# Two cross-attention layers, a gated feed-forward and a routed expert layer

A Trainium2 kernel in raw Bass, and a series of changes to it. Each change is traced through the code, then its result is given.

The kernel walks a list of units, in which PE fills PSUM banks and the scalar and vector engines read them, ordered by one `_filled` semaphore per kind and one `_read_` semaphore per kind and reading engine. In layer 0, `s0` multiplies bf16 stacks of split queries and keys in `r_k`; rows 48 and 49 add the negative maximum through ones in `k_stack`. In the second attention, `s1` multiplies `kb` (the same `r_k` bytes) and `mem_k_sb` by `qa`; row 64 holds ones against `nmt1`. The sync engine loads and stores by DMA, and gpsimd writes constants, inverse roots, split remainders, biases and squares. Waits on named semaphores order these, and gpsimd also waits for its own completions through `pool_step`.

## The inputs

The reference program's inputs, by name, type and shape:

~~~text
x: float32 [4, 256, 128]
ctx_1024: float32 [4, 256, 128]
L0_xattn_Wq: float32 [128, 128]
L0_xattn_bq: float32 [128]
L0_xattn_Wk: float32 [128, 128]
L0_xattn_bk: float32 [128]
L0_xattn_Wv: float32 [128, 128]
L0_xattn_bv: float32 [128]
L0_xattn_Wo: float32 [128, 128]
L0_xattn_bo: float32 [128]
L0_ffn_gate_w1: float32 [128, 128]
L0_ffn_gate_b1: float32 [128]
L0_ffn_gate_w2: float32 [8, 128]
L0_ffn_gate_b2: float32 [8]
L0_ffn_W1: float32 [512, 128]
L0_ffn_b1: float32 [512]
L0_ffn_W2: float32 [128, 512]
L0_ffn_b2: float32 [128]
L0_ffn_TW1: float32 [8, 512, 128]
L0_ffn_Tb1: float32 [8, 512]
L0_ffn_TW2: float32 [8, 128, 512]
L0_ffn_Tb2: float32 [8, 128]
L1_xattn_wq_w: float32 [128, 1024]
L1_xattn_wq_b: float32 [1024]
L1_xattn_wk_w: float32 [128, 1024]
L1_xattn_wk_b: float32 [1024]
L1_xattn_wv_w: float32 [128, 1024]
L1_xattn_wv_b: float32 [1024]
L1_xattn_mk: float32 [1, 128, 1024]
L1_xattn_mv: float32 [1, 128, 1024]
L1_xattn_wo_w: float32 [1024, 128]
L1_xattn_wo_b: float32 [128]
L1_ffn_Wr: float32 [128, 8]
L1_ffn_router_bias: float32 [8]
L1_ffn_Wg: float32 [4, 128, 64]
L1_ffn_Wu: float32 [4, 128, 64]
L1_ffn_Wd: float32 [4, 64, 128]
L1_ffn_conv_w: float32 [4, 1, 128]
L1_ffn_conv_b: float32 [128]
~~~

## The kernel

This version passes the check below. Parts that the changes do not touch are left out, as marked.

~~~python
from contextlib import ExitStack
import numpy as np
import concourse.bass as bass
from concourse import mybir
F32 = mybir.dt.float32
BF16 = mybir.dt.bfloat16
ALU = mybir.AluOpType
ACT = mybir.ActivationFunctionType
AX = mybir.AxisListType
P = 128
B, S, D = 4, 256, 128
T = B * S
NT = T // P
TB = S // P
H = 16
DK0 = D // H
DK1 = 64
MEM = 128
KT1 = (S + MEM) // P
E, F = 8, 512
J = P // E
FC = F // P
EM, EI = 4, 64
KC = 4
EPS = 1e-5
QPART = (0, 1, 0, 1, 0, 2)
KPART = (0, 0, 1, 1, 2, 0)
ST0 = len(QPART) * DK0
ST0X = ST0 + 2
PACK = {}
def _pack(name, *widths):
    at = 0
    for key, w in widths:
        PACK[key] = (name, at, w)
        at += w
    return at
N_EARLY = _pack("early", ("wk0", D), ("wv0", D), ("wq0", D), ("ident", P), ("bk0", 1), ("bq0", 1),
                ("gb1", 1), ("gb2", 1), ("b1", FC), ("bq1", H // 2), ("bk1", H // 2), ("convw", KC))
N_LATE = _pack("late", ("wo0", 4 * D), ("den_pick", 4 * H), ("den_spread", 4 * P), ("gw1", D), ("gw2", P),
               ("delta", J), ("w1", F), ("w2", FC * D), ("tb1", F), ("tb2", D), ("wgu", 2 * EM * EI),
               ("wd", 2 * D), ("wr", E), ("before", E * E))
ROWS = {}
_at = 0
for _k, _w in (("bv0", D), ("bo0", D), ("b2", D), ("bo1", D), ("convb", D), ("rb", E), ("bv1", H * DK1)):
    ROWS[_k] = (_at, _w)
    _at += _w
N_ROWS = _at
def schedule():
    units = []
    ring = [0]
    def small(kind, key, readers, banks=(0, 1)):
        units.append((kind, key, (banks[ring[0] % len(banks)],), readers))
        ring[0] += 1
# ... lines 54 to 120 left out
    for h in range(H):
        for qt in range(TB):
            small("a1", (0, h, qt), "v", wide)
    small("t1", (0,), "v", wide)
# ... lines 125 to 161 left out
def xattn_ffn_kernel(nc, x, ctx_t, early, late, rows, tw1, tw2, wq1, wk1, wv1, wo1, mem_k, mem_v, out):
# ... lines 163 to 171 left out
    with ExitStack() as ctx:
        def sb(name, shape, dt=F32):
            return ctx.enter_context(nc.sbuf_tensor(name, shape, dt))
        sems = {}
        def sem(name):
            if name not in sems:
                sems[name] = ctx.enter_context(nc.semaphore(name))
            return sems[name]
        psum = ctx.enter_context(nc.psum_tensor("psum", [P, 8, 512], F32))
        r_q = sb("r_q", [P, 2 * H * S])
        r_k = sb("r_k", [P, 2 * H * S])
        r_p = sb("r_p", [P, 4096])
        r_w = sb("r_w", [P, 6144])
        r_o = sb("r_o", [P, 4096])
        r_v = sb("r_v", [P, NT * H * DK1])
        tw_sb = [r_q[:, i * 4096:(i + 1) * 4096] for i in range(2)]
        qa = [r_q[:, i * H * S:(i + 1) * H * S].rearrange("p (h s) -> p h s", h=H) for i in range(2)]
        kb = [r_k[:, i * H * S:(i + 1) * H * S].rearrange("p (h s) -> p h s", h=H) for i in range(2)]
        half_k = H * S // 2
        stack = [r_k[:, i * half_k:(i + 1) * half_k].bitcast(BF16).rearrange("p (h s) -> p h s", h=H)
                 for i in range(4)]
        q_stack, k_stack = stack[:2], stack[2:]
        p0 = r_p[:, :].rearrange("p (n j k s) -> p n j k s", n=4, j=2, k=2)
        p1 = r_p[:, 0:4 * KT1 * S].rearrange("p (n k s) -> p n k s", n=4, k=KT1)
        mw1 = r_p[:, 0:B * F].rearrange("p (b f) -> p b f", b=B)
        mw2 = r_p[:, B * F:2 * B * F].rearrange("p (c b h) -> p c b h", c=FC, b=B)
        qk_f = [r_w[:, i * T:(i + 1) * T] for i in range(2)]
        rest = r_w[:, 2 * T:3 * T]
        part = [[r_w[:, 3 * T + (3 * i + n) * T // 2:3 * T + (3 * i + n + 1) * T // 2].bitcast(BF16)
                 for n in range(3)] for i in range(2)]
        wq1_sb, wk1_sb, wv1_sb, wo1_sb = (r_w[:, i * 1024:(i + 1) * 1024] for i in range(4))
        mem_k_sb = r_w[:, 4096:4096 + H * MEM].rearrange("p (h m) -> p h m", h=H)
        u0 = [r_o[:, i * 1024:(i + 1) * 1024] for i in range(2)]
        un0 = r_o[:, 2048:3072]
        ct1 = [r_o[:, i * 2048:(i + 1) * 2048].rearrange("p (c s) -> p c s", c=H // 2) for i in range(2)]
        ff_u = [r_o[:, i * 1024:(i + 1) * 1024] for i in range(2)]
        ff_y = [r_o[:, (2 + i) * 1024:(3 + i) * 1024] for i in range(2)]
        mem_v_sb = r_p[:, 4 * KT1 * S:4 * KT1 * S + H * DK1]
        v0 = r_v[:, 0:NT * H * 32].rearrange("p (t h e) -> p t h e", t=NT, h=H)
        v1 = r_v[:, :].rearrange("p (t n) -> p t n", t=NT)
        hid = [r_p[:, i * 256:(i + 1) * 256] for i in range(2)]
        hidt = [r_p[:, 512 + i * 256:512 + (i + 1) * 256] for i in range(2)]
        gu_t = [r_p[:, 1024 + i * 256:1024 + (i + 1) * 256] for i in range(2)]
        gu_w = [r_p[:, 1536 + i * 256:1536 + (i + 1) * 256] for i in range(2)]
        conv = r_p[:, 2560:2560 + T]
        ctx_sb = sb("ctx_sb", [P, T])
        early_sb = sb("early_sb", [P, N_EARLY])
        late_sb = sb("late_sb", [P, N_LATE])
        rows_sb = sb("rows_sb", [P, N_ROWS])
        xs = [sb("x0_sb", [P, NT, D]), sb("x1_sb", [P, NT, D]), sb("x2_sb", [P, NT, D])]
        xs.append(xs[0])
        xb = xs
        xn = sb("xn", [P, NT, D])
        xt = sb("xt", [P, T])
        stats = sb("stats", [P, NT, 6])
        mv = sb("mv", [P, NT, 2])
        veps = sb("veps", [P, NT])
        rstd = sb("rstd", [P, NT])
        minus_half = sb("minus_half", [P, NT])
        neg_max = sb("neg_max", [P, 2, TB, H])
        nm_rest = sb("nm_rest", [P, TB, H])
        nm_part = sb("nm_part", [P, TB, 2 * H], BF16)
        ident_bf = sb("ident_bf", [P, P], BF16)
        nmt0 = sb("nmt0", [2 * H, S], BF16)
        nmt1 = sb("nmt1", [H, S])
        rden1 = sb("rden1", [P, 2, S])
        rden0 = rden1[0:H, 0, :]
        ones64 = sb("ones64", [P, DK1])
        hsum = sb("hsum", [P, B])
        gate_relu = [r_p[:, b * S:(b + 1) * S] for b in range(B)]
        gcol = sb("gcol", [P, B])
        gdiag = sb("gdiag", [P, B, J])
        gwide = sb("gwide", [P, B, P])
        mb1 = sb("mb1", [P, FC, B])
        router = r_o[:, 2 * NT * E * E:2 * NT * E * E + 4 * NT * E].rearrange("p (n t e) -> p n t e", n=4, t=NT)
        cmp_gt, cmp_eq = (r_o[:, i * NT * E * E:(i + 1) * NT * E * E].rearrange("p (t i j) -> p t i j", t=NT, i=E)
                          for i in range(2))
        rank = sb("rank", [P, NT, E])
        cw_sum = sb("cw_sum", [P, 2, NT])
        stay = sb("stay", [P, NT])
        def pk(key, p=P):
            name, at, w = PACK[key]
            return (early_sb if name == "early" else late_sb)[0:p, at:at + w]
        def row(key):
            at, w = ROWS[key]
            return rows_sb[:, at:at + w]
        ident = pk("ident")
        scratch = nc.dram_tensor("parts_dram", [2, 3, P, T], BF16).ap()
        def ready(eng, kind, *key):
            n, banks = index[kind, key]
            eng.wait_ge(sem(kind + "_filled"), n)
            return banks[0]
        def bank(n, cols=slice(0, 512), parts_=slice(0, P)):
            return psum[parts_, n, cols]
        x_tiles = x.rearrange("(t p) d -> p t d", p=P)
        out_tiles = out.rearrange("(t p) d -> p t d", p=P)
        block = ctx.enter_context(nc.Block())
        @block.sync
        def _(sp):
            sp.dma_start(xs[0][:, :, :], x_tiles).then_inc(sem("x_loaded"), 16)
            sp.dma_start(ctx_sb[:, :], ctx_t).then_inc(sem("ctx_loaded"), 16)
            sp.dma_start(early_sb[:, :], early).then_inc(sem("early_loaded"), 16)
            sp.dma_start(rows_sb[:, :], rows.broadcast_to([P, N_ROWS])).then_inc(sem("rows_loaded"), 16)
            sp.dma_start(late_sb[:, :], late).then_inc(sem("late_loaded"), 16)
            for i in (1, 0):
                for n in range(3):
                    sp.wait_ge(sem(f"part{n}_ready"), 2 - i)
                    sp.dma_start(scratch[i, n], part[i][n]).then_inc(sem("parts_stored"), 16)
            sp.wait_ge(sem("parts_stored"), 6 * 16)
            sp.wait_ge(sem("stack_ones"), 2)
            def load_stacks(b):
                if b >= 2:
                    sp.wait_ge(sem("s0_filled"), index["s0", (b - 2, H // 2 - 1)][0])
                for i, to, of in ((1, k_stack[b % 2], KPART), (0, q_stack[b % 2], QPART)):
                    for g, n in enumerate(of):
                        src = scratch[i, n].rearrange("(h d) t -> d h t", d=DK0)[:, :, b * S:(b + 1) * S]
                        sp.dma_start(to[g * DK0:(g + 1) * DK0], src).then_inc(sem(f"stack_loaded{b % 2}"), 16)
            load_stacks(0)
            load_stacks(1)
            sp.dma_start(tw_sb[0], tw1).then_inc(sem("tw_loaded"), 16)
            sp.dma_start(tw_sb[1], tw2).then_inc(sem("tw_loaded"), 16)
            for w, to in ((wq1, wq1_sb), (wk1, wk1_sb), (wv1, wv1_sb), (wo1, wo1_sb)):
                sp.dma_start(to, w).then_inc(sem("w1_loaded"), 16)
            sp.dma_start(mem_k_sb[0:DK1], mem_k).then_inc(sem("w1_loaded"), 16)
            for b in range(B):
                sp.wait_ge(sem("t0_read_v"), b + 1)
                for n in range(2):
                    sp.dma_start(q_stack[b % 2][ST0 + n:ST0 + n + 1],
                                 nmt0[n * H:(n + 1) * H, :]).then_inc(sem("max0_stored"), 16)
                if b + 2 < B:
                    load_stacks(b + 2)
            sp.wait_ge(sem("y1_filled"), B)
            sp.dma_start(mem_v_sb, mem_v).then_inc(sem("memv_loaded"), 16)
            for b in range(B):
                sp.wait_ge(sem("t1_read_v"), b + 1)
                sp.dma_start(qa[b % 2][DK1:DK1 + 1], nmt1[:, :]).then_inc(sem("max1_stored"), 16)
            for t in range(NT):
                sp.wait_ge(sem("f3_read_v"), t + 1)
                sp.dma_start(out_tiles[:, t, :], xs[1][:, t, :]).then_inc(sem("out_stored"), 16)
            sp.wait_ge(sem("out_stored"), 16 * NT)
        @block.tensor
        def _(pe):
            def matmul(o, w, m, start=True, stop=True):
                return nc.tensor.matmul(o, w, m, start=start, stop=stop, skip_group_check=True)
            def k0(o, half):
                if half == 0:
                    pe.wait_ge(sem("ctx_loaded"), 16)
                    pe.wait_ge(sem("early_loaded"), 16)
                return matmul(bank(o), pk("wk0"), ctx_sb[:, half * 512:(half + 1) * 512])
            def v0_(o, half):
                for t in range(4):
                    at = half * 512 + t * P
                    mm = matmul(bank(o, slice(t * P, (t + 1) * P)), ctx_sb[:, at:at + P], pk("wv0"))
                return mm
            def transposes(layer, o, half):
                for b in range(2):
                    pe.wait_ge(sem("xn_ready"), layer * B + half * 2 + b + 1)
                    for t in range(TB):
                        n = b * TB + t
                        mm = nc.tensor.transpose(bank(o, slice(n * P, (n + 1) * P)), xn[:, half * 4 + n, :], ident)
                return mm
            def q0(o, half):
                pe.wait_ge(sem("xt0_read_a"), half + 1)
                return matmul(bank(o), pk("wq0"), xt[:, half * 512:(half + 1) * 512])
            def a0(o, b, u):
                if u == 0:
                    pe.wait_ge(sem(f"stack_loaded{b % 2}"), 12 * 16 * (b // 2 + 1))
                hp, qt = u // 2, u % 2
                for j in range(2):
                    h = 2 * hp + j
                    mm = matmul(bank(o, slice(j * S, (j + 1) * S)),
                                q_stack[b % 2][0:ST0, h, qt * P:(qt + 1) * P], k_stack[b % 2][0:ST0, h, :])
                return mm
            def t0(o, b):
                pe.wait_ge(sem("nm_part_ready"), b + 1)
                pe.wait_ge(sem("ident_ready"), 1)
                for qt in range(TB):
                    mm = nc.tensor.transpose(bank(o, slice(0, P), slice(0, 2 * H)).bitcast(BF16)[:, qt * P:(qt + 1) * P],
                                             nm_part[:, qt, :], ident_bf[:, :])
                return mm
            def s0(o, b, hp):
                if hp == 0:
                    pe.wait_ge(sem("max0_stored"), 2 * 16 * (b + 1))
                for j in range(2):
                    h = 2 * hp + j
                    for kt in range(TB):
                        mm = matmul(bank(o + j, slice(kt * S, (kt + 1) * S)),
                                    k_stack[b % 2][:, h, kt * P:(kt + 1) * P], q_stack[b % 2][:, h, :])
                return mm
            def o0(o, b, g):
                if b == 0 and g == 0:
                    pe.wait_ge(sem("v0_read_v"), 2)
                pe.wait_ge(sem("s0_read_a"), 8 * b + 2 * g + 2)
                for kt in range(TB):
                    for j in range(4):
                        pair = 8 * b + 2 * g + j // 2
                        mm = matmul(bank(o, slice(0, S), slice(32 * j, 32 * j + 32)),
                                    v0[:, b * TB + kt, 4 * g + j, :], p0[:, pair % 4, j % 2, kt, :],
                                    start=(kt == 0), stop=(kt == TB - 1))
                return mm
            def d0(o, b):
                if b == 0:
                    pe.wait_ge(sem("late_loaded"), 16)
                pe.wait_ge(sem("o0_read_a"), 4 * b + 4)
                for g in range(4):
                    mm = matmul(bank(o, slice(0, S), slice(0, H)), pk("den_pick")[:, g * H:(g + 1) * H],
                                u0[b % 2][:, g * S:(g + 1) * S], start=(g == 0), stop=(g == 3))
                return mm
            def e0(o, b, half):
                pe.wait_ge(sem("d0_read_v"), b + 1)
                for j in range(2):
                    g = 2 * half + j
                    mm = matmul(bank(o, slice(j * S, (j + 1) * S)), pk("den_spread", H)[:, g * P:(g + 1) * P],
                                rden0)
                return mm
            def w0(o, b):
                pe.wait_ge(sem("e0_read_v"), 2 * b + 2)
                for t in range(TB):
                    for g in range(4):
                        mm = matmul(bank(o, slice(t * P, (t + 1) * P)),
                                    un0[:, g * S + t * P:g * S + (t + 1) * P], pk("wo0")[:, g * D:(g + 1) * D],
                                    start=(g == 0), stop=(g == 3))
                return mm
            def v1_(o, t, half):
                if t == 0 and half == 0:
                    pe.wait_ge(sem("w1_loaded"), 5 * 16)
                return matmul(bank(o), ctx_sb[:, t * P:(t + 1) * P], wv1_sb[:, half * 512:(half + 1) * 512])
            def k1(o, b, c):
                return matmul(bank(o, slice(0, S)), wk1_sb[:, c * P:(c + 1) * P], ctx_sb[:, b * S:(b + 1) * S])
            def g1(o, half):
                pe.wait_ge(sem("xt1_read_a"), half + 1)
                return matmul(bank(o), pk("gw1"), xt[:, half * 512:(half + 1) * 512])
            def gc(o):
                pe.wait_ge(sem("g1_read_a"), 2)
                return matmul(bank(o, slice(0, B)), pk("gw2"), hsum[:, :])
            def mb(o):
                pe.wait_ge(sem("gc_read_v"), 1)
                for c in range(FC):
                    mm = matmul(bank(o, slice(c * B, (c + 1) * B)), pk("tb1")[:, c * P:(c + 1) * P], gcol[:, :])
                return mm
            def merge(i, o, k):
                if i == 0 and k == 0:
                    pe.wait_ge(sem("tw_loaded"), 2 * 16)
                    pe.wait_ge(sem("gdiag_ready"), 1)
                for n in range(8):
                    at = (k * 8 + n) * P if i == 0 else (n * FC + k) * P
                    mm = matmul(bank(o, slice(n * B * J, (n + 1) * B * J)), tw_sb[i][:, at:at + P],
                                gdiag[:, :, :].rearrange("p b j -> p (b j)"))
                return mm
            def u1(o, b, c2):
                if b == 0 and c2 == 0:
                    pe.wait_ge(sem("m1_read_v"), 4)
                for j in range(2):
                    c = 2 * c2 + j
                    mm = matmul(bank(o, slice(j * S, (j + 1) * S)), mw1[:, b, c * P:(c + 1) * P],
                                xt[:, b * S:(b + 1) * S])
                return mm
            def y1(o, b):
                if b == 0:
                    pe.wait_ge(sem("m2_read_v"), 4)
                pe.wait_ge(sem("ffy_ready"), b + 1)
                for t in range(TB):
                    for c in range(FC):
                        matmul(bank(o, slice(t * P, (t + 1) * P)), ff_y[b % 2][:, c * S + t * P:c * S + (t + 1) * P],
                               mw2[:, c, b, :], start=(c == 0), stop=False)
                    mm = matmul(bank(o, slice(t * P, (t + 1) * P)), gwide[:, b, :], pk("tb2"), start=False)
                return mm
            def q1(o, b, c):
                if b == 0 and c == 0:
                    pe.wait_ge(sem("xt2_read_a"), 2)
                return matmul(bank(o, slice(0, S)), wq1_sb[:, c * P:(c + 1) * P], xt[:, b * S:(b + 1) * S])
            def tops(ap):
                return ap.bitcast(BF16)[:, 1::2]
            def a1(o, b, h, qt):
                qn, kn = index["q1", (b, h // 2)][0], index["k1", (b, h // 2)][0]
                for who in ("a" if h % 2 == 0 else "v"):
                    pe.wait_ge(sem("q1_read_" + who), qn)
                    pe.wait_ge(sem("k1_read_" + who), kn)
                w = tops(qa[b % 2][0:DK1, h, qt * P:(qt + 1) * P])
                matmul(bank(o, slice(0, S)), w, tops(kb[b % 2][0:DK1, h, :]))
                return matmul(bank(o, slice(S, S + MEM)), w, tops(mem_k_sb[0:DK1, h, :]))
            def t1(o, b):
                pe.wait_ge(sem("a1_read_v"), H * TB * (b + 1))
                for qt in range(TB):
                    mm = nc.tensor.transpose(bank(o, slice(qt * P, (qt + 1) * P), slice(0, H)),
                                             neg_max[:, b % 2, qt, :], ident)
                return mm
            def s1(o, b, h):
                if h == 0:
                    pe.wait_ge(sem("max1_stored"), 16 * (b + 1))
                    pe.wait_ge(sem("kb_ones"), 2)
                for kt in range(KT1):
                    w = kb[b % 2][:, h, kt * P:(kt + 1) * P] if kt < TB else mem_k_sb[:, h, :]
                    mm = matmul(bank(o + kt // 2, slice((kt % 2) * S, (kt % 2 + 1) * S)), w,
                                qa[b % 2][:, h, :])
                return mm
            def o1(o, b, hp):
                pe.wait_ge(sem("s1_read_a"), H * b + 2 * hp + 2)
                if b == 0 and hp == 0:
                    pe.wait_ge(sem("memv_loaded"), 16)
                    pe.wait_ge(sem("ones64_ready"), 1)
                for den in range(2):
                    for kt in range(KT1):
                        for j in range(2):
                            h = 2 * hp + j
                            if den:
                                w = ones64[:, :]
                            elif kt < TB:
                                w = v1[:, b * TB + kt, h * DK1:(h + 1) * DK1]
                            else:
                                w = mem_v_sb[:, h * DK1:(h + 1) * DK1]
                            mm = matmul(bank(o, slice(den * S, (den + 1) * S), slice(j * DK1, (j + 1) * DK1)), w,
                                        p1[:, (H * b + h) % 4, kt, :], start=(kt == 0), stop=(kt == KT1 - 1))
                return mm
            def w1(o, b):
                pe.wait_ge(sem("o1_read_v"), (H // 2) * (b + 1))
                for t in range(TB):
                    for c in range(H // 2):
                        mm = matmul(bank(o, slice(t * P, (t + 1) * P)), ct1[b % 2][:, c, t * P:(t + 1) * P],
                                    wo1_sb[:, c * D:(c + 1) * D], start=(c == 0), stop=(c == H // 2 - 1))
                return mm
            def rt(o):
                pe.wait_ge(sem("xt3_read_a"), 2)
                for t in range(NT):
                    mm = matmul(bank(o, slice(t * E, (t + 1) * E)), xt[:, t * P:(t + 1) * P], pk("wr"))
                return mm
            def gu(o, t):
                return matmul(bank(o), xt[:, t * P:(t + 1) * P], pk("wgu"))
            def ht(o, t):
                pe.wait_ge(sem("hid_ready"), t + 1)
                for c in range(2):
                    mm = nc.tensor.transpose(bank(o, slice(c * P, (c + 1) * P)), hid[t % 2][:, c * P:(c + 1) * P],
                                             ident)
                return mm
            def f3(o, t):
                pe.wait_ge(sem("ht_read_a"), t + 1)
                if t == 0:
                    pe.wait_ge(sem("conv_ready"), 1)
                for c in range(2):
                    matmul(bank(o, slice(0, D)), hidt[t % 2][:, c * P:(c + 1) * P], pk("wd")[:, c * D:(c + 1) * D],
                           start=(c == 0), stop=False)
                return matmul(bank(o, slice(0, D)), conv[:, t * P:(t + 1) * P], ident, start=False)
# ... lines 514 to 528 left out
        def _(act):
            def done(ins, kind):
                return ins.then_inc(sem(kind + "_read_a"), 1)
            hsum_n = 0
            for kind, key, banks, readers in units:
# ... lines 534 to 536 left out
                if kind in ("k0", "q0"):
                    i, half = (1 if kind == "k0" else 0), key[0]
                    done(nc.scalar.activation(qk_f[i][:, half * 512:(half + 1) * 512], bank(o), ACT.Identity,
                                              bias=pk("bk0" if i else "bq0")), kind)
                elif kind in ("xt0", "xt1", "xt2", "xt3"):
                    layer, half = int(kind[2]), key[0]
# ... lines 543 to 550 left out
                elif kind == "s0":
                    b, hp = key
                    pair = 8 * b + hp
                    if pair >= 4:
                        act.wait_ge(sem("o0_filled"), (pair - 4) // 2 + 1)
                    ins = nc.scalar.activation(p0[:, pair % 4].rearrange("p j k s -> p (j k s)"),
                                               psum[:, o:o + 2, :].rearrange("p a n -> p (a n)"), ACT.Exp,
                                               scale=float(DK0) ** -0.5)
                    ins.then_inc(sem("s0_read_a"), 1)
                elif kind == "o0":
                    b, g = key
                    if b >= 2 and g == 0:
                        act.wait_ge(sem("e0_read_v"), 2 * (b - 2) + 2)
                        act.wait_ge(sem("d0_filled"), b - 1)
                    nc.scalar.activation(u0[b % 2][:, g * S:(g + 1) * S], bank(o, slice(0, S)),
                                         ACT.Copy).then_inc(sem("o0_read_a"), 1)
                elif kind == "g1":
                    act.wait_ge(sem("o0_filled"), 4 * B)
                    for j in range(2):
                        b = 2 * key[0] + j
                        ins = nc.scalar.activation(gate_relu[b], bank(o, slice(j * S, (j + 1) * S)), ACT.Relu,
                                                   bias=pk("gb1"), accum_out=hsum[:, b:b + 1])
                    done(ins, kind)
                elif kind in ("k1", "q1"):
                    b, c = key
                    if kind == "k1" and b == 0 and c == 0:
                        act.wait_ge(sem("s0_filled"), 8 * B)
                    if kind == "q1" and b == 0 and c == 0:
                        act.wait_ge(sem("m2_filled"), 4)
                    if b >= 2:
                        act.wait_ge(sem("s1_filled"), index["s1", (b - 2, 2 * c)][0])
                    to = (kb if kind == "k1" else qa)[b % 2]
                    done(nc.scalar.activation(to[0:DK1, 2 * c, :], bank(o, slice(0, S), slice(0, DK1)), ACT.Identity,
                                              bias=pk("bk1" if kind == "k1" else "bq1")[0:DK1, c:c + 1]), kind)
                elif kind == "u1":
                    b, c2 = key
                    if b == 0 and c2 == 0:
                        act.wait_ge(sem("mb_read_v"), 1)
                        act.wait_ge(sem("w0_filled"), B)
                    if b >= 2 and c2 == 0:
                        act.wait_ge(sem("ffy_ready"), b - 1)
# ... lines 592 to 600 left out
                elif kind == "s1":
# ... lines 602 to 607 left out
                    nc.scalar.activation(p1[:, n % 4].rearrange("p k s -> p (k s)"),
                                         psum[:, o:o + 2, :].rearrange("p a n -> p (a n)")[:, 0:KT1 * S], ACT.Exp,
                                         scale=float(DK1) ** -0.5).then_inc(sem("s1_read_a"), 1)
                elif kind == "rt":
                    nc.scalar.activation(router[:, 0].rearrange("p t e -> p (t e)"), bank(o, slice(0, NT * E)),
                                         ACT.Tanh, scale=0.5).then_inc(sem("rt_read_a"), 1)
                elif kind == "gu":
                    t = key[0]
                    if t == 0:
                        act.wait_ge(sem("o1_filled"), B * H // 2)
                    if t >= 2:
                        act.wait_ge(sem("gu_read_v"), t - 1)
                    nc.scalar.activation(gu_t[t % 2], bank(o, slice(0, 256)), ACT.Tanh,
                                         scale=0.5).then_inc(sem("gu_read_a"), 1)
                elif kind == "ht":
                    t = key[0]
                    if t >= 2:
                        act.wait_ge(sem("f3_filled"), t - 1)
                    nc.scalar.activation(hidt[t % 2], bank(o, slice(0, 256)), ACT.Copy).then_inc(sem("ht_read_a"), 1)
        @block.gpsimd
        def _(pool):
            steps = [0]
            def then(ins):
                steps[0] += 1
                ins.then_inc(sem("pool_step"), 1)
                pool.wait_ge(sem("pool_step"), steps[0])
            then(nc.gpsimd.memset(minus_half[:, :], -0.5))
            def inverse_root(layer, b):
                if layer * B + b:
                    pool.wait_ge(sem("rstd_ready"), layer * B + b)
                t = slice(b * TB, (b + 1) * TB)
                pool.wait_ge(sem("mv_ready"), layer * B + b + 1)
                then(nc.gpsimd.tensor_scalar(veps[:, t], mv[:, t, 1], EPS, None, ALU.add))
                nc.gpsimd.tensor_tensor(rstd[:, t], veps[:, t], minus_half[:, t], ALU.pow).then_inc(sem("rstd_ready"), 1)
            for b in range(B):
                inverse_root(0, b)
            pool.wait_ge(sem("rstd_ready"), B)
            then(nc.gpsimd.memset(r_k[DK1:P, :], 0.0))
            for i in range(2):
                then(nc.gpsimd.memset(q_stack[i][0:DK1], 0.0))
                nc.gpsimd.memset(k_stack[i][0:DK1], 1.0).then_inc(sem("stack_ones"), 1)
                pool.wait_ge(sem("stack_ones"), i + 1)
            for i in (1, 0):
                n = 1 - i
                pool.wait_ge(sem("k0_read_a" if i else "q0_read_a"), 2)
                pool.wait_ge(sem("part0_ready"), n + 1)
                if n:
                    pool.wait_ge(sem("part2_ready"), n)
                nc.gpsimd.tensor_tensor(rest, qk_f[i], part[i][0], ALU.subtract).then_inc(sem("rest_ready"), 1)
                pool.wait_ge(sem("part1_ready"), n + 1)
                nc.gpsimd.tensor_tensor(part[i][2], rest, part[i][1], ALU.subtract).then_inc(sem("part2_ready"), 1)
            pool.wait_ge(sem("parts_stored"), 6 * 16)
            pool.wait_ge(sem("part2_ready"), 2)
            then(nc.gpsimd.memset(mem_k_sb[DK1:P], 0.0))
            then(nc.gpsimd.memset(mem_k_sb[DK1:DK1 + 1], 1.0))
            pool.wait_ge(sem("rows_loaded"), 16)
            def add_bias(layer, b, key, value=None):
                for t in range(b * TB, (b + 1) * TB):
                    ins = nc.gpsimd.tensor_tensor(xb[layer][:, t, :], xs[layer][:, t, :], row(key), ALU.add)
                ins.then_inc(sem("bias_added"), 1)
            for b in range(B):
                pool.wait_ge(sem("xn_ready"), b + 1)
                add_bias(0, b, "bo0")
            for b in range(B):
                inverse_root(1, b)
                pool.wait_ge(sem("xn_ready"), B + b + 1)
                add_bias(1, b, "b2")
            pool.wait_ge(sem("s0_filled"), B * H // 2)
            pool.wait_ge(sem("bias_added"), 2 * B)
            for i in range(2):
                nc.gpsimd.memset(kb[i][DK1:DK1 + 1], 1.0).then_inc(sem("kb_ones"), 1)
                pool.wait_ge(sem("kb_ones"), i + 1)
            def square(b):
                pool.wait_ge(sem("u1_read_a"), 2 * b + 2)
                if b >= 2:
                    pool.wait_ge(sem("y1_filled"), b - 1)
                nc.gpsimd.tensor_tensor(ff_y[b % 2], ff_u[b % 2], ff_u[b % 2], ALU.mult).then_inc(sem("square_ready"), 1)
            square(0)
            for b in range(B):
                if b + 1 < B:
                    square(b + 1)
                inverse_root(2, b)
                pool.wait_ge(sem("xn_ready"), 2 * B + b + 1)
                add_bias(2, b, "bo1")
            for b in range(B):
                inverse_root(3, b)
                pool.wait_ge(sem("xn_ready"), 3 * B + b + 1)
                add_bias(3, b, "convb")
        @block.vector
        def _(dve):
            steps = [0]
            def then(ins):
                steps[0] += 1
                ins.then_inc(sem("vector_step"), 1)
                dve.wait_ge(sem("vector_step"), steps[0])
            def signal(ins, kind):
                return ins.then_inc(sem(kind + "_read_v"), 1)
            def moments(layer, b):
                src = xs[layer]
                for t in range(b * TB, (b + 1) * TB):
                    ins = nc.vector.bn_stats(stats[:, t, :], src[:, t, :])
                then(ins)
                for t in range(b * TB, (b + 1) * TB):
                    ins = nc.vector.bn_aggr(mv[:, t, :], stats[:, t, :])
                ins.then_inc(sem("mv_ready"), 1)
            def normalise(layer, b):
                dve.wait_ge(sem("rstd_ready"), layer * B + b + 1)
                if layer:
                    dve.wait_ge(sem(f"xt{layer - 1}_filled"), 2)
                for t in range(b * TB, (b + 1) * TB):
                    ins = nc.vector.tensor_scalar(xn[:, t, :], xs[layer][:, t, :], mv[:, t, 0:1], rstd[:, t:t + 1],
                                                  ALU.subtract, ALU.mult)
                ins.then_inc(sem("xn_ready"), 1)
            def two_parts(i):
                n = 1 - i
                dve.wait_ge(sem("k0_read_a" if i else "q0_read_a"), 2)
                nc.vector.tensor_copy(part[i][0], qk_f[i]).then_inc(sem("part0_ready"), 1)
                dve.wait_ge(sem("rest_ready"), n + 1)
                nc.vector.tensor_copy(part[i][1], rest).then_inc(sem("part1_ready"), 1)
# ... lines 727 to 737 left out
            def cubic(b):
                u, y = ff_u[b % 2], ff_y[b % 2]
                dve.wait_ge(sem("square_ready"), b + 1)
                then(nc.vector.tensor_scalar(y, y, 0.044715, 1.0, ALU.mult, ALU.add))
                nc.vector.tensor_tensor(y, y, u, ALU.mult).then_inc(sem("cubic_ready"), 1)
                dve.wait_ge(sem("tanh_ready"), b + 1)
                nc.vector.scalar_tensor_tensor(y, y, 1.0, u, ALU.add, ALU.mult).then_inc(sem("ffy_ready"), 1)
            def routing():
# ... lines 746 to 767 left out
                then(nc.vector.tensor_tensor(stay[:, :], cw[:, :, EM], cw[:, :, EM + 2], ALU.add))
                dve.wait_ge(sem("bias_added"), 4 * B)
                for t in range(NT):
                    ins = nc.vector.scalar_tensor_tensor(xs[2][:, t, :], xn[:, t, :], stay[:, t:t + 1],
# ... lines 772 to 792 left out
            for kind, key, banks, readers in units:
# ... lines 794 to 839 left out
                elif kind in ("w0", "w1"):
                    b, layer = key[0], 0 if kind == "w0" else 2
                    dve.wait_ge(sem("bias_added"), layer * B + b + 1)
                    signal(nc.vector.tensor_tensor(
                        xs[layer + 1][:, b * TB:(b + 1) * TB, :].rearrange("p t d -> p (t d)"), bank(o, slice(0, S)),
                        xb[layer][:, b * TB:(b + 1) * TB, :].rearrange("p t d -> p (t d)"), ALU.add), kind)
                    dve.wait_ge(sem(kind + "_read_v"), b + 1)
                    moments(layer + 1, b)
                    normalise(layer + 1, b)
                elif kind == "v1":
                    t, half = key
                    cols = slice(half * 512, (half + 1) * 512)
                    if t == 0 and half == 0:
                        dve.wait_ge(sem("o0_filled"), 4 * B)
                    signal(nc.vector.tensor_tensor(v1[:, t, cols], bank(o), row("bv1")[:, cols], ALU.add), kind)
                elif kind in ("k1", "q1"):
                    b, c = key
                    if kind == "k1" and b == 0 and c == 0:
                        dve.wait_ge(sem("s0_filled"), 8 * B)
                    if kind == "q1" and b == 0 and c == 0:
                        dve.wait_ge(sem("m2_filled"), 4)
                    if b >= 2:
                        dve.wait_ge(sem("s1_filled"), index["s1", (b - 2, 2 * c + 1)][0])
                    to = (kb if kind == "k1" else qa)[b % 2]
                    signal(nc.vector.tensor_scalar(to[0:DK1, 2 * c + 1, :], bank(o, slice(0, S), slice(DK1, P)),
                                                   pk("bk1" if kind == "k1" else "bq1")[DK1:P, c:c + 1], None,
                                                   ALU.add), kind)
                elif kind == "gc":
                    signal(nc.vector.tensor_scalar(gcol[:, :], bank(o, slice(0, B)), 1.0 / S, pk("gb2"), ALU.mult,
                                                   ALU.add), kind)
                    dve.wait_ge(sem("gc_read_v"), 1)
                    for b in range(B):
                        ins = nc.vector.tensor_scalar(gdiag[:, b, :], pk("delta"), gcol[:, b:b + 1], None, ALU.mult)
                    ins.then_inc(sem("gdiag_ready"), 1)
                    for b in range(B):
                        ins = nc.vector.tensor_scalar(gwide[:, b, :], ident, 0.0, gcol[:, b:b + 1], ALU.mult, ALU.add)
                    then(ins)
                    ins = nc.vector.tensor_scalar(gwide[:, :, :].rearrange("p b n -> p (b n)"),
                                                  gwide[:, :, :].rearrange("p b n -> p (b n)"), 2.0, None, ALU.mult)
                    then(ins)
                elif kind == "mb":
                    signal(nc.vector.tensor_tensor(mb1[:, :, :], bank(o, slice(0, FC * B)).rearrange(
                        "p (c b) -> p c b", c=FC), pk("b1").unsqueeze(2).to_broadcast([P, FC, B]), ALU.add), kind)
                elif kind == "m1":
                    k = key[0]
                    if k == 0:
                        dve.wait_ge(sem("o0_filled"), 4 * B)
                    signal(nc.vector.tensor_tensor(
                        mw1[:, :, k * P:(k + 1) * P].rearrange("p b (c j) -> p c b j", j=J),
                        bank(o).rearrange("p (c b j) -> p c b j", b=B, j=J),
                        pk("w1")[:, k * P:(k + 1) * P].rearrange("p (c j) -> p c j", j=J).unsqueeze(2).to_broadcast(
# ... lines 891 to 900 left out
                elif kind == "y1":
                    b = key[0]
                    dve.wait_ge(sem("bias_added"), B + b + 1)
                    signal(nc.vector.scalar_tensor_tensor(
                        xs[2][:, b * TB:(b + 1) * TB, :].rearrange("p t d -> p (t d)"), bank(o, slice(0, S)), 0.5,
                        xb[1][:, b * TB:(b + 1) * TB, :].rearrange("p t d -> p (t d)"), ALU.mult, ALU.add), kind)
                    dve.wait_ge(sem("y1_read_v"), b + 1)
                    moments(2, b)
# ... lines 909 to 952 left out
def _layout(inp):
    g = {k: np.ascontiguousarray(np.asarray(v)) for k, v in inp.items()}
    def cols(v, n=P):
        return np.ascontiguousarray(v.reshape(-1, n).T)
# ... lines 957 to 980 left out
    pack["delta"] = np.tile(np.eye(J, dtype=np.float32), (E, 1))
# ... lines 982 to 990 left out
    pack["before"] = np.tile(np.tril(np.ones((E, E), np.float32), -1).reshape(1, -1), (P, 1))
# ... lines 992 to 997 left out
    return {
# ... lines 999 to 1005 left out
        "wo1": g["L1_xattn_wo_w"].reshape(H // 2, P, D).transpose(1, 0, 2).reshape(P, -1),
        "mem_k": g["L1_xattn_mk"][0].reshape(MEM, H, DK1).transpose(2, 1, 0),
        "mem_v": g["L1_xattn_mv"][0],
    }
def kernel(**inputs):
# ... lines 1011 to 1014 left out
    for name, a in _layout(inputs).items():
        a = np.ascontiguousarray(a)
        arrays[f"in_{name}"] = a
        args.append(nc.dram_tensor(f"in_{name}", a.shape, F32, kind="ExternalInput").ap())
    args.append(nc.dram_tensor("out_x", (T, D), F32, kind="ExternalOutput").ap())
# ... lines 1020 to 1023 left out
~~~

## The check

Each version is built for the chip and then run in the instruction-level simulator with its race detector on. The run must end, and the outputs must be finite and agree with the reference within bounds. A version can fail by a data race (a PSUM bank conflict among them), a semaphore race, a deadlock, NaN or inf, wrong values, a read of memory that it has not written, or a refusal by the build. The simulator fills memory that was never written with NaN and refuses most reads of bytes that still belong to an earlier tile.

## Change 1, to the kernel above

~~~diff
--- before.py
+++ after.py
@@ -658,8 +658,8 @@
                 nc.gpsimd.tensor_tensor(part[i][2], rest, part[i][1], ALU.subtract).then_inc(sem("part2_ready"), 1)
             pool.wait_ge(sem("parts_stored"), 6 * 16)
             pool.wait_ge(sem("part2_ready"), 2)
-            then(nc.gpsimd.memset(mem_k_sb[DK1:P], 0.0))
-            then(nc.gpsimd.memset(mem_k_sb[DK1:DK1 + 1], 1.0))
+            nc.gpsimd.memset(mem_k_sb[DK1:DK1 + 1], 1.0).then_inc(sem("kb_ones"), 1)
+            pool.wait_ge(sem("kb_ones"), 1)
             pool.wait_ge(sem("rows_loaded"), 16)
             def add_bias(layer, b, key, value=None):
                 for t in range(b * TB, (b + 1) * TB):
~~~

The memset of `mem_k_sb[DK1:P]` to zero is removed, and the memset of row `DK1` to one now increments `kb_ones`, on which gpsimd waits for 1. Two things are to be checked: whether every `mem_k_sb` row that `s1` contracts holds the value its product needs, and whether `kb_ones` at 2 means that both `kb` ones rows are written.

`mem_k_sb` is columns 4096 to 6143 of `r_w`, where `part[0][2]` and all of `part[1]` lay on 128 partitions. The DMA of `mem_k` fills rows 0 to 63, the memset row 64. `s1` contracts `mem_k_sb[:, h, :]` with `qa`, whose rows 65 to 127 hold `tw1` and `tw2`. Rows 65 to 127 keep split bits, so the memory scores gain false terms.

The new increment brings `kb_ones` to 1 before the `kb` loop. There the wait for 1 is already met, and the wait for 2 after the memset of `kb[1]` is met by the memset of `kb[0]`. At 2, `kb[1]` is not covered, and gpsimd issues `square(0)` once `u1_read_a` is 2.

The Trainium skill (GPSIMD Engine Reference) says that consecutive Pool instructions are no barrier between Q7 cores. Here the one-row memset at partition 64 can run on core 0 while core 4 writes partitions 64 to 79 of `ff_y[0]`. Two cores can write one slice together, a race. It is met before the false scores, because `s1` needs `y1_filled` at 4 and so `square(0)`.

Verdict: it fails with a data race.

Result: the version failed with a data race.

~~~text
RaceCondition: Serialization hazard (Pool instruction with Q7 core 0 writing SBUF partitions 64-79 then Pool instruction with Q7 core 4 writing SBUF partitions 64-79): the earlier instruction is Pool instruction #50 and engine Pool is only synchronized with Pool instructions through #49 when the current instruction issues; two Q7 cores both reading, or both writing, the same 16 SBUF partitions at the same time can corrupt data and hang the Pool engine (seen on trn2 hardware). Make the Pool engine wait for the earlier instruction's completion before it issues the current one.
Earlier instruction:
I-3611 :  PL Memset wait:S[kb_ones]>=1 out=[dt.float32@r_k_set+528384:[[8192, 1], [1, 4096]]] mode=Const constant=1065353216  update:S[kb_ones]++1
Current instruction:
[cut]
~~~

## Change 2, to the kernel above

~~~diff
--- before.py
+++ after.py
@@ -238,7 +238,7 @@
         rden0 = rden1[0:H, 0, :]
         ones64 = sb("ones64", [P, DK1])
         hsum = sb("hsum", [P, B])
-        gate_relu = [r_p[:, b * S:(b + 1) * S] for b in range(B)]
+        gate_relu = r_p[:, 0:S]
         gcol = sb("gcol", [P, B])
         gdiag = sb("gdiag", [P, B, J])
         gwide = sb("gwide", [P, B, P])
@@ -278,7 +278,7 @@
                     sp.wait_ge(sem(f"part{n}_ready"), 2 - i)
                     sp.dma_start(scratch[i, n], part[i][n]).then_inc(sem("parts_stored"), 16)
             sp.wait_ge(sem("parts_stored"), 6 * 16)
-            sp.wait_ge(sem("stack_ones"), 2)
+            sp.wait_ge(sem("stack_ones"), 1)
             def load_stacks(b):
                 if b >= 2:
                     sp.wait_ge(sem("s0_filled"), index["s0", (b - 2, H // 2 - 1)][0])
@@ -356,7 +356,7 @@
                     h = 2 * hp + j
                     for kt in range(TB):
                         mm = matmul(bank(o + j, slice(kt * S, (kt + 1) * S)),
-                                    k_stack[b % 2][:, h, kt * P:(kt + 1) * P], q_stack[b % 2][:, h, :])
+                                    k_stack[b % 2][0:ST0X, h, kt * P:(kt + 1) * P], q_stack[b % 2][0:ST0X, h, :])
                 return mm
             def o0(o, b, g):
                 if b == 0 and g == 0:
@@ -459,11 +459,11 @@
             def s1(o, b, h):
                 if h == 0:
                     pe.wait_ge(sem("max1_stored"), 16 * (b + 1))
-                    pe.wait_ge(sem("kb_ones"), 2)
+                    pe.wait_ge(sem("kb_ones"), 1)
                 for kt in range(KT1):
-                    w = kb[b % 2][:, h, kt * P:(kt + 1) * P] if kt < TB else mem_k_sb[:, h, :]
+                    w = kb[b % 2][0:DK1 + 1, h, kt * P:(kt + 1) * P] if kt < TB else mem_k_sb[0:DK1 + 1, h, :]
                     mm = matmul(bank(o + kt // 2, slice((kt % 2) * S, (kt % 2 + 1) * S)), w,
-                                qa[b % 2][:, h, :])
+                                qa[b % 2][0:DK1 + 1, h, :])
                 return mm
             def o1(o, b, hp):
                 pe.wait_ge(sem("s1_read_a"), H * b + 2 * hp + 2)
@@ -568,7 +568,7 @@
                     act.wait_ge(sem("o0_filled"), 4 * B)
                     for j in range(2):
                         b = 2 * key[0] + j
-                        ins = nc.scalar.activation(gate_relu[b], bank(o, slice(j * S, (j + 1) * S)), ACT.Relu,
+                        ins = nc.scalar.activation(gate_relu, bank(o, slice(j * S, (j + 1) * S)), ACT.Relu,
                                                    bias=pk("gb1"), accum_out=hsum[:, b:b + 1])
                     done(ins, kind)
                 elif kind in ("k1", "q1"):
@@ -631,7 +631,12 @@
                 steps[0] += 1
                 ins.then_inc(sem("pool_step"), 1)
                 pool.wait_ge(sem("pool_step"), steps[0])
+            then(nc.gpsimd.memset(k_stack[0][0:64], 1.0))
+            nc.gpsimd.memset(k_stack[1][0:64], 1.0).then_inc(sem("stack_ones"), 1)
+            pool.wait_ge(sem("stack_ones"), 1)
             then(nc.gpsimd.memset(minus_half[:, :], -0.5))
+            for i in range(2):
+                then(nc.gpsimd.memset(kb[i][DK1:DK1 + 1], 1.0))
             def inverse_root(layer, b):
                 if layer * B + b:
                     pool.wait_ge(sem("rstd_ready"), layer * B + b)
@@ -641,12 +646,6 @@
                 nc.gpsimd.tensor_tensor(rstd[:, t], veps[:, t], minus_half[:, t], ALU.pow).then_inc(sem("rstd_ready"), 1)
             for b in range(B):
                 inverse_root(0, b)
-            pool.wait_ge(sem("rstd_ready"), B)
-            then(nc.gpsimd.memset(r_k[DK1:P, :], 0.0))
-            for i in range(2):
-                then(nc.gpsimd.memset(q_stack[i][0:DK1], 0.0))
-                nc.gpsimd.memset(k_stack[i][0:DK1], 1.0).then_inc(sem("stack_ones"), 1)
-                pool.wait_ge(sem("stack_ones"), i + 1)
             for i in (1, 0):
                 n = 1 - i
                 pool.wait_ge(sem("k0_read_a" if i else "q0_read_a"), 2)
@@ -658,8 +657,8 @@
                 nc.gpsimd.tensor_tensor(part[i][2], rest, part[i][1], ALU.subtract).then_inc(sem("part2_ready"), 1)
             pool.wait_ge(sem("parts_stored"), 6 * 16)
             pool.wait_ge(sem("part2_ready"), 2)
-            then(nc.gpsimd.memset(mem_k_sb[DK1:P], 0.0))
-            then(nc.gpsimd.memset(mem_k_sb[DK1:DK1 + 1], 1.0))
+            nc.gpsimd.memset(mem_k_sb[DK1:DK1 + 1], 1.0).then_inc(sem("kb_ones"), 1)
+            pool.wait_ge(sem("kb_ones"), 1)
             pool.wait_ge(sem("rows_loaded"), 16)
             def add_bias(layer, b, key, value=None):
                 for t in range(b * TB, (b + 1) * TB):
@@ -672,11 +671,6 @@
                 inverse_root(1, b)
                 pool.wait_ge(sem("xn_ready"), B + b + 1)
                 add_bias(1, b, "b2")
-            pool.wait_ge(sem("s0_filled"), B * H // 2)
-            pool.wait_ge(sem("bias_added"), 2 * B)
-            for i in range(2):
-                nc.gpsimd.memset(kb[i][DK1:DK1 + 1], 1.0).then_inc(sem("kb_ones"), 1)
-                pool.wait_ge(sem("kb_ones"), i + 1)
             def square(b):
                 pool.wait_ge(sem("u1_read_a"), 2 * b + 2)
                 if b >= 2:
@@ -867,7 +861,6 @@
                 elif kind == "gc":
                     signal(nc.vector.tensor_scalar(gcol[:, :], bank(o, slice(0, B)), 1.0 / S, pk("gb2"), ALU.mult,
                                                    ALU.add), kind)
-                    dve.wait_ge(sem("gc_read_v"), 1)
                     for b in range(B):
                         ins = nc.vector.tensor_scalar(gdiag[:, b, :], pk("delta"), gcol[:, b:b + 1], None, ALU.mult)
                     ins.then_inc(sem("gdiag_ready"), 1)
~~~

Ones rows are set at the start of gpsimd, `s0` and `s1` contract fewer partitions, `gate_relu` becomes one buffer, and the `gc_read_v` wait on the vector engine goes. Two things are to be checked: whether the four `activation` writes to the shared `gate_relu` are safe without a wait between them, and whether `gcol` is complete when the `gdiag` and `gwide` instructions read it.

Each `g1` unit issues two activations, `j` 0 and 1, so the two units make four writes of the one buffer `r_p[:, 0:S]`. ACT waits for `o0_filled` at 16 ahead of each pair, and `done(ins, kind)` puts an increment of `g1_read_a` on the second activation only. The first carries no increment, so no wait ahead of the second can see its completion. The second is only queued behind it and writes the same 256 columns on 128 partitions: an unordered write after write, which the race detector refuses. The sums that `gc` contracts lie in distinct columns `hsum[:, b:b + 1]`, so on a chip this overlap would not harm them.

`gcol` is written by the instruction that raises `gc_read_v`, and the next one takes `gcol[:, b:b + 1]` as its scalar with no wait between. The Trainium skill (VectorE: DVE Perf Modes) says that the pipeline flush does not protect such a read and that the scalar is read stale. This second fault comes later, because the `gc` matmul waits for `g1_read_a` at 2.

Verdict: it fails with a data race.

Result: the version failed with a data race.

~~~text
RaceCondition: Single-core race (core 0)
WRITE(r_p) without proper synchronization with prior op WRITE(r_p) which is Activation instruction #56, but this WRITE is only synchronized with Activation instructions through #55.
Prior Instruction I-3058 : ACT Activation wait:S[o0_filled]>=16 out=[dt.float32@r_p_set:[[4096, 128], [1, 256]], dt.float32@hsum_set:[[4, 128], [1, 1]]] in=[dt.float32@psum_set+2560:[[4096, 128], [1, 256]], dt.float32@early_sb_set+514:[[540, 128], [1, 1]], 1, 0] func=ActivationFunctionType.Relu 
Current Instruction I-3059 : ACT Activation out=[dt.float32@r_p_set:[[4096, 128], [1, 256]], dt.float32@hsum_set+1:[[4, 128], [1, 1]]] in=[dt.float32@psum_set+2816:[[4096, 128], [1, 256]], dt.float32@early_sb_set+514:[[540, 128], [1, 1]], 1, 0] func=ActivationFunctionType.Relu  update:S[g1_read_a]++1
~~~

## Change 3, to the kernel above

~~~diff
--- before.py
+++ after.py
@@ -278,7 +278,7 @@
                     sp.wait_ge(sem(f"part{n}_ready"), 2 - i)
                     sp.dma_start(scratch[i, n], part[i][n]).then_inc(sem("parts_stored"), 16)
             sp.wait_ge(sem("parts_stored"), 6 * 16)
-            sp.wait_ge(sem("stack_ones"), 2)
+            sp.wait_ge(sem("stack_ones"), 1)
             def load_stacks(b):
                 if b >= 2:
                     sp.wait_ge(sem("s0_filled"), index["s0", (b - 2, H // 2 - 1)][0])
@@ -356,7 +356,7 @@
                     h = 2 * hp + j
                     for kt in range(TB):
                         mm = matmul(bank(o + j, slice(kt * S, (kt + 1) * S)),
-                                    k_stack[b % 2][:, h, kt * P:(kt + 1) * P], q_stack[b % 2][:, h, :])
+                                    k_stack[b % 2][0:ST0X, h, kt * P:(kt + 1) * P], q_stack[b % 2][0:ST0X, h, :])
                 return mm
             def o0(o, b, g):
                 if b == 0 and g == 0:
@@ -459,11 +459,11 @@
             def s1(o, b, h):
                 if h == 0:
                     pe.wait_ge(sem("max1_stored"), 16 * (b + 1))
-                    pe.wait_ge(sem("kb_ones"), 2)
+                    pe.wait_ge(sem("kb_ones"), 1)
                 for kt in range(KT1):
-                    w = kb[b % 2][:, h, kt * P:(kt + 1) * P] if kt < TB else mem_k_sb[:, h, :]
+                    w = kb[b % 2][0:DK1 + 1, h, kt * P:(kt + 1) * P] if kt < TB else mem_k_sb[0:DK1 + 1, h, :]
                     mm = matmul(bank(o + kt // 2, slice((kt % 2) * S, (kt % 2 + 1) * S)), w,
-                                qa[b % 2][:, h, :])
+                                qa[b % 2][0:DK1 + 1, h, :])
                 return mm
             def o1(o, b, hp):
                 pe.wait_ge(sem("s1_read_a"), H * b + 2 * hp + 2)
@@ -631,7 +631,12 @@
                 steps[0] += 1
                 ins.then_inc(sem("pool_step"), 1)
                 pool.wait_ge(sem("pool_step"), steps[0])
+            then(nc.gpsimd.memset(k_stack[0][0:64], 1.0))
+            nc.gpsimd.memset(k_stack[1][0:64], 1.0).then_inc(sem("stack_ones"), 1)
+            pool.wait_ge(sem("stack_ones"), 1)
             then(nc.gpsimd.memset(minus_half[:, :], -0.5))
+            for i in range(2):
+                then(nc.gpsimd.memset(kb[i][DK1:DK1 + 1], 1.0))
             def inverse_root(layer, b):
                 if layer * B + b:
                     pool.wait_ge(sem("rstd_ready"), layer * B + b)
@@ -641,12 +646,6 @@
                 nc.gpsimd.tensor_tensor(rstd[:, t], veps[:, t], minus_half[:, t], ALU.pow).then_inc(sem("rstd_ready"), 1)
             for b in range(B):
                 inverse_root(0, b)
-            pool.wait_ge(sem("rstd_ready"), B)
-            then(nc.gpsimd.memset(r_k[DK1:P, :], 0.0))
-            for i in range(2):
-                then(nc.gpsimd.memset(q_stack[i][0:DK1], 0.0))
-                nc.gpsimd.memset(k_stack[i][0:DK1], 1.0).then_inc(sem("stack_ones"), 1)
-                pool.wait_ge(sem("stack_ones"), i + 1)
             for i in (1, 0):
                 n = 1 - i
                 pool.wait_ge(sem("k0_read_a" if i else "q0_read_a"), 2)
@@ -658,8 +657,8 @@
                 nc.gpsimd.tensor_tensor(part[i][2], rest, part[i][1], ALU.subtract).then_inc(sem("part2_ready"), 1)
             pool.wait_ge(sem("parts_stored"), 6 * 16)
             pool.wait_ge(sem("part2_ready"), 2)
-            then(nc.gpsimd.memset(mem_k_sb[DK1:P], 0.0))
-            then(nc.gpsimd.memset(mem_k_sb[DK1:DK1 + 1], 1.0))
+            nc.gpsimd.memset(mem_k_sb[DK1:DK1 + 1], 1.0).then_inc(sem("kb_ones"), 1)
+            pool.wait_ge(sem("kb_ones"), 1)
             pool.wait_ge(sem("rows_loaded"), 16)
             def add_bias(layer, b, key, value=None):
                 for t in range(b * TB, (b + 1) * TB):
@@ -672,11 +671,6 @@
                 inverse_root(1, b)
                 pool.wait_ge(sem("xn_ready"), B + b + 1)
                 add_bias(1, b, "b2")
-            pool.wait_ge(sem("s0_filled"), B * H // 2)
-            pool.wait_ge(sem("bias_added"), 2 * B)
-            for i in range(2):
-                nc.gpsimd.memset(kb[i][DK1:DK1 + 1], 1.0).then_inc(sem("kb_ones"), 1)
-                pool.wait_ge(sem("kb_ones"), i + 1)
             def square(b):
                 pool.wait_ge(sem("u1_read_a"), 2 * b + 2)
                 if b >= 2:
~~~

The ones rows of `k_stack` and `kb` are set at the start of gpsimd, the zero fills go, and `s0` and `s1` contract only `ST0X` and `DK1 + 1` partitions. Two things are to be checked: whether row `DK1` of `kb` keeps its ones through the use of `r_k` as stacks, and whether `stack_ones` and `kb_ones` at 1 each cover every memset their waiters need.

Row `DK1` of `kb[0]` and `kb[1]` is partition 64 of `r_k`, set to 1.0 by two memsets under `then`. In the stack phase `load_stacks` writes rows 0 to 47, the `nmt0` DMAs write rows 48 and 49, and `s0` reads `0:ST0X`, 50 rows. `k1` then writes `to[0:DK1]`, rows 0 to 63. All of these stay below partition 64, so the ones stand when `s1` contracts 65 rows. Rows 48 and 49 of `k_stack` keep the 1.0 of their memset, since the loads end at row 47.

The memset of `k_stack[0]` is under `then`, so gpsimd waits for its completion before it issues that of `k_stack[1]`, which makes `stack_ones` 1. The wait of the sync engine for 1 covers both.

`kb_ones` is raised once, by the memset of `mem_k_sb[DK1:DK1 + 1]`. gpsimd issues it after the `pool_step` waits for both `kb` rows, after `parts_stored` at 96 and after `part2_ready` at 2. PE's wait for 1 therefore covers all three ones rows.

Verdict: it passes the check.

Result: the version passed the check.

## Change 4, to the kernel above

~~~diff
--- before.py
+++ after.py
@@ -459,11 +459,11 @@
             def s1(o, b, h):
                 if h == 0:
                     pe.wait_ge(sem("max1_stored"), 16 * (b + 1))
-                    pe.wait_ge(sem("kb_ones"), 2)
+                    pe.wait_ge(sem("kb_ones"), 1)
                 for kt in range(KT1):
-                    w = kb[b % 2][:, h, kt * P:(kt + 1) * P] if kt < TB else mem_k_sb[:, h, :]
+                    w = kb[b % 2][0:DK1 + 1, h, kt * P:(kt + 1) * P] if kt < TB else mem_k_sb[0:DK1 + 1, h, :]
                     mm = matmul(bank(o + kt // 2, slice((kt % 2) * S, (kt % 2 + 1) * S)), w,
-                                qa[b % 2][:, h, :])
+                                qa[b % 2][0:DK1 + 1, h, :])
                 return mm
             def o1(o, b, hp):
                 pe.wait_ge(sem("s1_read_a"), H * b + 2 * hp + 2)
~~~

The matmuls of `s1` contract partitions 0 to `DK1` instead of all 128, and its wait on `kb_ones` drops from 2 to 1. Two things are to be checked: whether partitions 0 to `DK1` of `kb`, `mem_k_sb` and `qa` hold every term of the scores, and whether the memset of row `DK1` of `kb[1]` is ordered before the first `s1` that reads it.

`k1` and `q1` fill `to[0:DK1]`, rows 0 to 63 of `kb` and `qa`, even heads on ACT and odd heads on the vector engine. The DMA of `mem_k` fills rows 0 to 63 of `mem_k_sb`. Row 64 is 1.0 in `kb` and `mem_k_sb`, and `nmt1` in `qa`. Rows 65 to 127 of `r_k` and `mem_k_sb` were set to 0.0, so their products with the `tw1` and `tw2` values left in `qa` were zero. The 65 partitions hold every term.

The memset of `kb[0]` brings `kb_ones` to 1 and that of `kb[1]` to 2. gpsimd waits for 2 before `square(0)`, which raises `square_ready`. `cubic` waits for `square_ready` before it raises `ffy_ready`, and `y1` waits for `ffy_ready`. The sync engine waits for `y1_filled` at `B`, 4, before it stores any `nmt1`, and `s1` waits for `max1_stored` at 16 or more. Every `s1` therefore follows both memsets, whatever value of `kb_ones` it asks for itself.

Verdict: it passes the check.

Result: the version passed the check.

## Change 5, to the kernel above

~~~diff
--- before.py
+++ after.py
@@ -278,7 +278,7 @@
                     sp.wait_ge(sem(f"part{n}_ready"), 2 - i)
                     sp.dma_start(scratch[i, n], part[i][n]).then_inc(sem("parts_stored"), 16)
             sp.wait_ge(sem("parts_stored"), 6 * 16)
-            sp.wait_ge(sem("stack_ones"), 2)
+            sp.wait_ge(sem("stack_ones"), 1)
             def load_stacks(b):
                 if b >= 2:
                     sp.wait_ge(sem("s0_filled"), index["s0", (b - 2, H // 2 - 1)][0])
@@ -356,7 +356,7 @@
                     h = 2 * hp + j
                     for kt in range(TB):
                         mm = matmul(bank(o + j, slice(kt * S, (kt + 1) * S)),
-                                    k_stack[b % 2][:, h, kt * P:(kt + 1) * P], q_stack[b % 2][:, h, :])
+                                    k_stack[b % 2][0:ST0X, h, kt * P:(kt + 1) * P], q_stack[b % 2][0:ST0X, h, :])
                 return mm
             def o0(o, b, g):
                 if b == 0 and g == 0:
~~~

The sync engine waits for `stack_ones` at 1 instead of 2 before `load_stacks`, and the `s0` matmuls contract only the first `ST0X` partitions. Two things are to be checked: whether the memsets of `q_stack[1]` and `k_stack[1]` are ordered before the DMAs of `load_stacks(1)`, and whether rows 0 to `ST0X` of both stacks hold every term that `s0` needs.

In the sync engine's program the wait on `stack_ones` stands behind six stores of `part[i][n]`. The stores of `part[1][2]` and `part[0][2]` wait for `part2_ready` at 1 and 2. gpsimd raises `part2_ready` in the loop that comes after the stack memsets, and at the end of those it has waited for `stack_ones` at 2. The memset of `q_stack[1]` is under `then` and precedes that of `k_stack[1]`. When `parts_stored` is 96, `stack_ones` is already 2, so the wait for 1 weakens nothing and `load_stacks(1)` follows both memsets.

`ST0X` is 50. Rows 0 to 47 of both stacks come from the 12 DMAs that `a0` waits for through `stack_loaded`. Rows 48 and 49 are 1.0 in `k_stack`, and in `q_stack` the `nmt0` rows that `max0_stored` counts. In rows 50 to 63 `q_stack` is 0.0 against 1.0, and rows 64 to 127 are 0.0 in both. The dropped products are all zero, so the 50 rows hold every term of the scores.

Verdict: it passes the check.

Result: the version passed the check.

## Change 6, on top of change 3

~~~diff
--- before.py
+++ after.py
@@ -356,7 +356,7 @@
                     h = 2 * hp + j
                     for kt in range(TB):
                         mm = matmul(bank(o + j, slice(kt * S, (kt + 1) * S)),
-                                    k_stack[b % 2][0:ST0X, h, kt * P:(kt + 1) * P], q_stack[b % 2][0:ST0X, h, :])
+                                    k_stack[b % 2][:, h, kt * P:(kt + 1) * P], q_stack[b % 2][:, h, :])
                 return mm
             def o0(o, b, g):
                 if b == 0 and g == 0:
~~~

The `s0` matmuls again contract all 128 partitions of `k_stack` and `q_stack` instead of the first `ST0X`, and the memsets stay as they were. Two things are to be checked: whether every row of `q_stack` and `k_stack` from `ST0X` to `P` is written before `s0` reads it, and whether the products of those rows add zero to the scores.

The printed writes of `r_k` ahead of the first `s0` are these: 1.0 in rows 0 to 63 of both `k_stack` halves, 1.0 in row 64 of `kb[0]` and `kb[1]`, the loads into rows 0 to 47 of the stacks, and `nmt0` into rows 48 and 49 of `q_stack`. With `[:, h, ...]` the matmul reads 128 rows. Rows 65 to 127 of both operands, 63 rows, and rows 50 to 63 of `q_stack`, 14 rows, are unwritten. The wait for `max0_stored` at 32 covers only rows 48 and 49. The first `s0`, with `b` 0 and `hp` 0, reads memory that was not written.

Those rows would not add zero either, since the simulator's fill there is NaN. Row 64 is a second fault: its fp32 ones, read as bf16, alternate 0.0 and 1.0 in both stacks. It adds 1.0 wherever query and key columns are both odd. The unwritten read is met first, because the operands are read before any product is formed.

Verdict: it reads memory that it has not written, or goes out of bounds.

Result: the version read memory that it had not written, or went out of bounds.

~~~text
RuntimeError: Attempt to read data for sbuf tensor r_k (id: 7) accessed memory that's partially uninitialized
~~~
